# A change to a kernel

A Trainium2 kernel in raw Bass. Each change is traced through the code before it is run; then its result is given, and at the end why.

## The inputs

From the reference program:

~~~python
kernel_name = 'mk_audio_tower_d2_tok_audfeat512_r4_c654dd'
~~~

The reference program's inputs, by name, type and shape:

~~~text
x: float32 [16, 256, 64]
L0_tok_W: float32 [128, 320]
L0_tok_b: float32 [128]
L0_tok_gamma: float32 [128]
L0_tok_beta: float32 [128]
L0_attn_Wq: float32 [128, 128]
L0_attn_Wk: float32 [128, 128]
L0_attn_Wv: float32 [128, 128]
L0_attn_Wo: float32 [128, 128]
L0_attn_lq1: float32 [8]
L0_attn_lk1: float32 [8]
L0_attn_lq2: float32 [8]
L0_attn_lk2: float32 [8]
L0_attn_subln_w: float32 [16]
L0_attn_n1_w: float32 [128]
L0_attn_n1_b: float32 [128]
L0_attn_n2_w: float32 [128]
L0_attn_n2_b: float32 [128]
L0_attn_mln1_w: float32 [128]
L0_attn_mln1_b: float32 [128]
L0_attn_mW1: float32 [512, 128]
L0_attn_mb1: float32 [512]
L0_attn_mln2_w: float32 [512]
L0_attn_mln2_b: float32 [512]
L0_attn_mW2: float32 [128, 512]
L0_attn_mb2: float32 [128]
L0_ffn_ln1_g: float32 [128]
L0_ffn_ln1_b: float32 [128]
L0_ffn_wq: float32 [128, 128]
L0_ffn_wk: float32 [128, 128]
L0_ffn_wv: float32 [128, 128]
L0_ffn_wo: float32 [128, 128]
L0_ffn_ln2_g: float32 [128]
L0_ffn_ln2_b: float32 [128]
L0_ffn_wr: float32 [128, 64]
L0_ffn_w1: float32 [64, 128, 512]
L0_ffn_b1: float32 [64, 512]
L0_ffn_w2: float32 [64, 512, 128]
L0_ffn_b2: float32 [64, 128]
L1_attn_Wl: float32 [16, 128, 128]
L1_attn_bl: float32 [16, 128]
L1_attn_Wq: float32 [16, 128, 32]
L1_attn_Wk: float32 [16, 128, 32]
L1_attn_Wv: float32 [16, 128, 32]
L1_attn_Wo: float32 [128, 512]
L1_attn_bo: float32 [128]
L1_ffn_gate_w: float32 [128, 16]
L1_ffn_gate_b: float32 [16]
L1_ffn_w1: float32 [16, 128, 256]
L1_ffn_b1: float32 [16, 256]
L1_ffn_w2: float32 [16, 256, 128]
L1_ffn_b2: float32 [16, 128]
L1_ffn_gamma: float32 [16, 128]
L1_ffn_beta: float32 [16, 128]
~~~

## The kernel

This version passes the check below. Parts that the changes do not touch are left out, as marked.

~~~python
import numpy as np
import concourse.bass as bass
from concourse import mybir
from contextlib import ExitStack
F32 = mybir.dt.float32
BF16 = mybir.dt.bfloat16
U32 = mybir.dt.uint32
I32 = mybir.dt.int32
ALU = mybir.AluOpType
ACT = mybir.ActivationFunctionType
AX = mybir.AxisListType
P = 128
BATCH, FRAMES, CH = 16, 256, 64
CONTEXT = 5
SEQ = FRAMES - (CONTEXT - 1)
WIN = CONTEXT * CH
D = 128
TOK = SEQ // 2
TILES = 4
PAIR = TILES * TOK
ROUNDS = BATCH // 2
N_TOKENS = BATCH * SEQ
EPS = 1e-5
H0, HD0 = 16, 8
V0, VD0 = 8, 16
LAMBDA_INIT = 0.8 - 0.6 * float(np.exp(-0.3 * 0))
MLP = 512
H1, HD1 = 8, 16
E0, F0 = 64, 512
TOP = 2
CAP = 2 * (N_TOKENS * TOP // E0)
H2, HD2 = 16, 32
E1, F1 = 16, 256
EXPERTS_A_ROUND = 2
C_ROUNDS = E0 // EXPERTS_A_ROUND
DROPPED = 1 << 15
MASKED = -1e30
NC_F = MLP // P
ZERO_ROWS = 16
assert CAP == SEQ and LAMBDA_INIT > 0
PHASE_ROUNDS = {"S": 1, "A": ROUNDS, "B": ROUNDS, "C": C_ROUNDS, "D": ROUNDS}
class Signal:
    def __init__(self, sem, growth):
        self.sem, self.growth, self.start = sem, growth, {}
        total = 0
        for phase, rounds in PHASE_ROUNDS.items():
            self.start[phase] = total
            total += rounds * growth.get(phase, 0)
    def value(self, phase, i, n):
        base = self.start[phase] + n
        return i * self.growth.get(phase, 0) + base
def build(nc, T, out):
    with ExitStack() as ctx:
        build_in(nc, T, out, ctx)
def build_in(nc, T, out, ctx):
    def sb(name, shape, dt=F32):
        return ctx.enter_context(nc.sbuf_tensor(name, shape, dt))
    def part(of, at, shape):
        size = int(np.prod(shape[1:]))
        ap = of[0:shape[0], at:at + size]
        if len(shape) == 2:
            return ap
        names = "abc"[:len(shape) - 1]
        return ap.rearrange(f"p ({' '.join(names)}) -> p {' '.join(names)}", **dict(zip(names, shape[1:])))
    def parts(of, at, *shapes):
        found = []
        for shape in shapes:
            found.append(part(of, at, shape))
            at += int(np.prod(shape[1:]))
        assert at <= of.shape[1], at
        return found
    def signal(name, **growth):
        return Signal(ctx.enter_context(nc.semaphore(name)), growth)
    slot_x = nc.dram_tensor("slot_x", [E0 * CAP, D], F32, kind="Internal").ap()
    slot_y = nc.dram_tensor("slot_y", [E0 * CAP, D], F32, kind="Internal").ap()
    psS = [ctx.enter_context(nc.psum_tensor(f"psS{j}", [P, 512], F32)) for j in range(4)]
    psT = [ctx.enter_context(nc.psum_tensor(f"psT{j}", [P, 512], F32)) for j in range(2)]
    psO = ctx.enter_context(nc.psum_tensor("psO", [P, 512], F32))
    psG = ctx.enter_context(nc.psum_tensor("psG", [P, 512], F32))
    psPV = [psO, psG]
    LATE = 7232
    arena = sb("arena", [P, LATE + 2 * E1 * D])
    y_all = sb("y_all", [P, E1 * F1])
    ident = sb("ident", [P, P])
    before = sb("before", [P, P])
    ones = sb("ones", [P, P])
# ... lines 87 to 127 left out
    b1t = sb("b1t", [P, NC_F, E0])
# ... lines 129 to 146 left out
    bn_m = sb("bn_m", [P, 1])
    bn_c = sb("bn_c", [P, 1])
    hx_all = sb("hx_all", [TOK, ROUNDS * TILES * D])
    gates_all = sb("gates_all", [TOK, ROUNDS * TILES * TOP])
    slots_all = sb("slots_all", [TOK, ROUNDS * TILES * TOP], U32)
    hT = sb("hT", [P, PAIR])
    h = sb("h", [TOK, TILES, D])
    u = sb("u", [TOK, TILES, D])
    n_ = sb("n_", [TOK, TILES, D])
    m_ = sb("m_", [TOK, TILES, D])
    h1 = sb("h1", [TOK, TILES, D])
    xT = sb("xT", [P, PAIR])
    qT = sb("qT", [P, 4, PAIR])
    kT = sb("kT", [P, 4, PAIR])
    big, sq = qT, kT
    v17 = sb("v17", [TOK, TILES, 8, 17])
    head_rows = sb("head_rows", [P, 4])
    k_head = [sb(f"k_head{j}", [P, SEQ]) for j in range(4)]
    nmax = sb("nmax", [TOK, 4, 2])
# ... lines 166 to 191 left out
    pos_e = sb("pos_e", [TOK, TILES, E0])
    carry = sb("carry", [TOK, E0])
    pos_h = sb("pos_h", [TOK, TILES, TOP, E0])
    pos = sb("pos", [TOK, TILES * TOP])
    keep = sb("keep", [TOK, TILES * TOP])
    slot_f = sb("slot_f", [TOK, TILES * TOP])
    drop_f = sb("drop_f", [TOK, TILES * TOP])
    slot_s = sb("slot_s", [TOK, TILES * TOP])
    slot_l = sb("slot_l", [TOK, TILES * TOP])
    slot_u = sb("slot_u", [TOK, TILES * TOP], U32)
    x2 = sb("x2", [TOK, TILES, D])
    in_flight = [parts(arena, s * LATE // 2, [P, F0], [P, NC_F, D], [1, D], [TOK, 2, D], [P, CAP], [P, NC_F, CAP], [TOK, 2, D])
                 for s in range(2)]
    we1, we2, be2, xe, xeT, he, ye = zip(*in_flight)
    v33, gy, hm0, hm1, nrm0, nrm1, nrg, acc = parts(
        arena, 0, [TOK, TILES, H2, HD2 + 1], [TOK, TILES * TOP, D], [P, 2, PAIR], [P, 2, PAIR], [TOK, TILES, D],
        [TOK, TILES, D], [TOK, TILES, D], [TOK, TILES, D])
    hm, nrm = (hm0, hm1), (nrm0, nrm1)
    slot_c = sb("slot_c", [TOK, TILES * TOP], U32)
    gate_c = sb("gate_c", [TOK, TILES * TOP])
    hot1 = sb("hot1", [TOK, TILES, TOP, E1])
    comb2 = sb("comb2", [TOK, TILES, TOP, E1])
    comb = sb("comb", [TOK, TILES, E1])
# ... lines 215 to 221 left out
    LN_B, LN_D = 7, 2
    FM_B, FM_D = 6, 2
    HEADS_B, HEADS_D = 2 * (H0 + H1), 2 * H2
    loaded = signal("loaded", S=0)
    loaded_e = signal("loaded_e", S=0)
# ... lines 227 to 282 left out
    x2_ready = signal("x2_ready", B=1)
    route_psum = signal("route_psum", B=1)
    top_diff = signal("top_diff", B=1, D=1)
    top_exp = signal("top_exp", B=1, D=1)
    hot_ready = signal("hot_ready", B=1)
    rank_psum = signal("rank_psum", B=1)
    slots_ready = signal("slots_ready", B=1)
    scattered = signal("scattered", B=16 * TILES * TOP)
    N = EXPERTS_A_ROUND
    ew_in = [signal(f"ew_in{s}", C=16 * 4) for s in range(2)]
    xe_psum = signal("xe_psum", C=N)
    xe_T = signal("xe_T", C=N)
    eu_psum = signal("eu_psum", C=2 * N)
    eu_act = signal("eu_act", C=2 * N)
    ed_psum = [signal(f"ed_psum{s}", C=1) for s in range(2)]
    ye_ready = signal("ye_ready", C=N)
    ye_out = [signal(f"ye_out{s}", C=16) for s in range(2)]
    idx_ready = signal("idx_ready", D=1)
    gathered = signal("gathered", D=16 * TILES * TOP)
    cat_psum = signal("cat_psum", D=4)
    cat_T = signal("cat_T", D=4)
    gate_psum = signal("gate_psum", D=1)
    comb_ready = signal("comb_ready", D=1)
    combT_psum = signal("combT_psum", D=1)
    combT_ready = signal("combT_ready", D=1)
    beta_psum = signal("beta_psum", D=1)
# ... lines 309 to 322 left out
    def hold(eng, sig, phase, i, n):
        eng.wait_ge(sig.sem, sig.value(phase, i, n))
    def hold_apart(eng, sig, phase, i, n):
        name = str(eng.engine)
        if name not in due:
            due[name] = eng.alloc_register(f"due_{len(due)}")
        eng.reg_mov(due[name], sig.value(phase, i, n))
        eng.wait_ge(ready.sem, 1)
        eng.wait_ge(sig.sem, due[name])
    def bc(ap, axis, shape):
        return ap.unsqueeze(axis).broadcast_to(shape)
    tile = lambda t: slice(t * TOK, (t + 1) * TOK)
    def column(name):
        return T[name].rearrange("(p o) -> p o", o=1)
# ... lines 337 to 356 left out
    expert_loads = [
        (w1e[:, :, :], T["L1_ffn_w1"].rearrange("e d f -> d e f")),
        (w2e[:, :, :, :].rearrange("p e c d -> p (e c) d"), T["L1_ffn_w2"].rearrange("e (c p) d -> p (e c) d", p=P)),
        (gamma_b[:, :, :].rearrange("p e d -> p (e d)"), T["L1_ffn_gamma"].rearrange("e d -> (e d)").partition_broadcast(TOK)),
        (beta_e[:, :], T["L1_ffn_beta"]),
        (b2_row1[:, :, :].rearrange("o e d -> o (e d)"), T["L1_ffn_b2"].rearrange("(o e) d -> o (e d)", o=1)),
    ]
    def heads(ap, n, hd):
        return ap.rearrange("p (n d) -> p n d", d=hd)
# ... lines 366 to 378 left out
    RING = 4
    N_TURNS = len(turns)
# ... lines 381 to 383 left out
    def take_turned(eng, copy, phase, i, off, m, causal_):
        hold(eng, turned, phase, i, off + m + 1)
        if m >= 2:
            hold(eng, mixed, phase, i, off + m - 1)
        if causal_:
            copy(eng, probT[m % 2][:, 0:SEQ], psT[m % 2][0:TOK, 0:SEQ])
            copy(eng, probT[m % 2][:, SEQ + TOK:2 * SEQ], psT[m % 2][0:TOK, SEQ + TOK:2 * SEQ]).then_inc(taken[m % 2].sem, 1)
        else:
            copy(eng, probT[m % 2][:, :], psT[m % 2][0:TOK, 0:2 * SEQ]).then_inc(taken[m % 2].sem, 1)
    def gates(dve, v, phase, i, link):
        hold(dve, top_exp, phase, i, 1)
        link(phase, i, v.tensor_scalar(den[:, :], ex[:, :], 1.0, None, ALU.add))
        link(phase, i, v.reciprocal(gate[:, :, 0], den[:, :]))
        link(phase, i, v.tensor_tensor(gate[:, :, 1], ex[:, :], gate[:, :, 0], ALU.mult))
    CONSTS = 3 + 3 + 6 + 1 + 4 + 1
    CLEARS = E0 * CAP // (126 * ZERO_ROWS)
    block = ctx.enter_context(nc.Block())
    @block.sync
    def _(sp):
        for dst, src in loads:
            sp.dma_start(dst, src, allow_slow_non_contiguous=True).then_inc(loaded.sem, 16)
        sp.wait_ge(const_made.sem, CONSTS)
        rows = slot_x.rearrange("(n p r) d -> n p (r d)", p=126, r=ZERO_ROWS)
        for n in range(rows.shape[0]):
            sp.dma_start(rows[n], zero_t[:, :]).then_inc(cleared.sem, 16)
        with sp.Fori(0, ROUNDS) as i:
            hold_apart(sp, win_psum, "A", i, 0)
            for b in range(2):
                for half in range(2):
                    src = bass.AP(T["x"].tensor, (i * 2 + b) * (FRAMES * CH) + half * TOK * CH,
                                  [[CH, TOK], [1, WIN]])
                    sp.dma_start(xw[:, 2 * b + half, :], src).then_inc(win_in.sem, 16)
        sp.wait_ge(scattered.sem, scattered.value("C", 0, 0))
        sp.wait_ge(round_done.sem, round_done.value("C", 0, 0))
        for dst, src in expert_loads:
            sp.dma_start(dst, src, allow_slow_non_contiguous=True).then_inc(loaded_e.sem, 16)
        with sp.Fori(0, C_ROUNDS) as i:
            for s in range(2):
                e = i * 2 + s
                hold_apart(sp, ed_psum[s], "C", i, 0)
                sp.dma_start(xe[s][:, :, :], bass.AP(slot_x.tensor, e * (CAP * D), [[D, TOK], [TOK * D, 2], [1, D]])).then_inc(ew_in[s].sem, 16)
                sp.dma_start(we1[s][:, :], bass.AP(T["L0_ffn_w1"].tensor, e * (D * F0), [[F0, P], [1, F0]])).then_inc(ew_in[s].sem, 16)
                sp.dma_start(we2[s][:, :, :], bass.AP(T["L0_ffn_w2"].tensor, e * (D * F0), [[D, P], [P * D, NC_F], [1, D]])).then_inc(ew_in[s].sem, 16)
                sp.dma_start(be2[s][:, :], bass.AP(T["L0_ffn_b2"].tensor, e * D, [[D, 1], [1, D]])).then_inc(ew_in[s].sem, 16)
        with sp.Fori(0, ROUNDS) as i:
            hold_apart(sp, me_acc, "D", i, E1)
            sp.dma_start(bass.AP(out.tensor, i * (PAIR * D), [[D, TOK], [TOK * D, TILES], [1, D]]),
                         acc[:, :, :]).then_inc(stored.sem, 16)
        sp.wait_ge(stored.sem, 16 * ROUNDS)
    @block.gpsimd
    def _(pool):
        g = nc.gpsimd
        g.memset(ident[:, :], 0.0).then_inc(const_made.sem, 1)
        g.memset(before[:, :], 1.0).then_inc(const_made.sem, 1)
        g.memset(causal[:, :], 0.0).then_inc(const_made.sem, 1)
        pool.wait_ge(const_made.sem, 3)
        g.affine_select(out=ident[:, :], in_=ident[:, :], compare_op=ALU.not_equal, fill=1.0, base=0,
                        pattern=[[-1, P]], channel_multiplier=1).then_inc(const_made.sem, 1)
        g.affine_select(out=before[:, :], in_=before[:, :], compare_op=ALU.is_gt, fill=0.0, base=0,
                        pattern=[[1, P]], channel_multiplier=-1).then_inc(const_made.sem, 1)
        g.affine_select(out=causal[:, :], in_=causal[:, :], compare_op=ALU.is_ge, fill=MASKED, base=0,
                        pattern=[[-1, TOK]], channel_multiplier=1).then_inc(const_made.sem, 1)
        g.memset(ones[:, :], 1.0).then_inc(const_made.sem, 1)
        g.memset(frac[:, :], 1.0 / MLP).then_inc(const_made.sem, 1)
        g.memset(eps_t[:, :], EPS).then_inc(const_made.sem, 1)
        g.memset(mhalf[:, :], -0.5).then_inc(const_made.sem, 1)
        g.memset(zero_t[:, :], 0.0).then_inc(const_made.sem, 1)
        g.memset(carry[:, :], 0.0).then_inc(const_made.sem, 1)
        g.iota(iota_i[:, :], pattern=[[1, E0]], base=0, channel_multiplier=0).then_inc(const_made.sem, 1)
        for w in (wq0, wk0, wq1, wk1):
            g.memset(w[:, :, :], 0.0).then_inc(const_made.sem, 1)
        g.memset(v17[:, :, :, VD0:VD0 + 1], 1.0).then_inc(const_made.sem, 1)
        pool.wait_ge(bn_link.sem, 1)
        g.tensor_tensor(bn_e[:, :], bn_mv[:, 1:2], eps_t[:, 0:1], ALU.add).then_inc(bn_pool.sem, 1)
        pool.wait_ge(bn_pool.sem, 1)
        g.tensor_tensor(bn_r[:, :], bn_e[:, :], mhalf[:, 0:1], ALU.pow).then_inc(bn_pool.sem, 1)
        def rstd(phase, i, k, n, src, e_sig, mid, r_sig, dst, given):
            hold_apart(pool, given, phase, i, k + 1)
            g.tensor_tensor(mid, src, eps_t[0:TOK, 0:n], ALU.add).then_inc(e_sig.sem, 1)
            hold_apart(pool, e_sig, phase, i, k + 1)
            g.tensor_tensor(dst, mid, mhalf[0:TOK, 0:n], ALU.pow).then_inc(r_sig.sem, 1)
        def norm(phase, i, k):
            rstd(phase, i, k, TILES, ln_mv[:, :, 1], ln_eps, ln_e[:, :], ln_rstd, ln_r[:, :], ln_aggr)
        with pool.Fori(0, ROUNDS) as i:
# ... lines 468 to 473 left out
            for k in range(4, LN_B):
                norm("B", i, k)
            pool.wait_ge(cleared.sem, 16 * CLEARS)
            hold_apart(pool, slots_ready, "B", i, 1)
            for t in range(TILES):
                for k in range(TOP):
                    c = t * TOP + k
                    g.indirect_dma_start(out=slot_x, out_offset=bass.IndirectOffsetOnAxis(ap=slot_u[:, c:c + 1], axis=0),
                                         in_=x2[:, t, :], in_offset=None, bounds_check=E0 * CAP - 1,
                                         oob_is_err=False).then_inc(scattered.sem, 16)
        with pool.Fori(0, C_ROUNDS) as i:
            for s in range(2):
                hold_apart(pool, ye_ready, "C", i, s + 1)
                g.dma_start(bass.AP(slot_y.tensor, (i * 2 + s) * (CAP * D), [[D, TOK], [TOK * D, 2], [1, D]]),
                            ye[s][:, :, :]).then_inc(ye_out[s].sem, 16)
        for s in range(2):
            pool.wait_ge(ye_out[s].sem, 16 * C_ROUNDS)
        with pool.Fori(0, ROUNDS) as i:
            hold_apart(pool, idx_ready, "D", i, 1)
            for c in range(TILES * TOP):
                g.indirect_dma_start(out=gy[:, c, :], out_offset=None, in_=slot_y,
                                     in_offset=bass.IndirectOffsetOnAxis(ap=slot_c[:, c:c + 1], axis=0),
                                     bounds_check=E0 * CAP - 1, oob_is_err=False).then_inc(gathered.sem, 16)
            norm("D", i, 0)
            norm("D", i, 1)
            def scale(e):
                s = e % 2
                rstd("D", i, e, TILES, e_mv[s][:, :, 1], me_e, e_e[:, :], me_r, e_r[:, :], me_var)
                hold_apart(pool, me_r, "D", i, e + 1)
                g.tensor_tensor(e_s[s][:, :], e_r[:, :], comb[:, :, e], ALU.mult).then_inc(me_scale.sem, 1)
# ... lines 504 to 514 left out
    def _(act):
        a = nc.scalar
        act.wait_ge(prep_done.sem, STEP_VBB)
        a.activation(lam_e[:, :], lam_s[:, :], ACT.Exp).then_inc(prep_act.sem, 1)
        act.wait_ge(ready.sem, 1)
        with act.Fori(0, ROUNDS) as i:
            hold_apart(act, conv_psum, "A", i, 1)
            a.activation(y_all[:, bass.ds(i * PAIR, PAIR)], psG[:, 0:PAIR], ACT.Relu,
                         bias=colv["L0_tok_b"][:, :]).then_inc(y_ready.sem, 1)
        def feature_major(phase, i, k, weight, bias):
            hold(act, fm_psum, phase, i, k + 1)
            more = {}
            if weight is not None:
                more["scale"] = weight[:, :]
            if bias is not None:
                more["bias"] = bias[:, :]
            a.activation(xT[:, :], psG[:, 0:PAIR], ACT.Identity, **more).then_inc(fm_ready.sem, 1)
        def queries(phase, i, k, groups, scale, bias):
            for g in range(groups):
                hold(act, q_psum, phase, i, k + g + 1)
                more = {"bias": bias[:, g:g + 1]} if bias is not None else {}
                a.activation(qT[:, g, :], psS[g][:, 0:PAIR], ACT.Identity, scale=scale, **more).then_inc(q_ready.sem, 1)
        def attention(phase, i, off, steps, causal_):
            for m in range(steps + 1):
# ... lines 539 to 547 left out
                if m >= 1 and (m - 1) % 2 == 1:
                    take(act, phase, i, off, m - 1, causal_)
        def take_copy(eng, dst, src):
            return nc.scalar.copy(dst, src) if eng is act else nc.vector.tensor_copy(dst, src)
        def take(eng, phase, i, off, m, causal_):
            take_turned(eng, take_copy, phase, i, off, m, causal_)
        act.wait_ge(bn_ready.sem, 1)
        with act.Fori(0, ROUNDS) as i:
            hold_apart(act, round_done, "B", i, 0)
            a.activation(hT[:, :], y_all[:, bass.ds(i * PAIR, PAIR)], ACT.Identity,
                         bias=bn_c[:, :], scale=bn_s[:, :]).then_inc(hT_ready.sem, 1)
            feature_major("B", i, 0, colv["L0_attn_n1_w"], colv["L0_attn_n1_b"])
            queries("B", i, 0, 4, HD0 ** -0.5, None)
# ... lines 561 to 563 left out
            for c in range(NC_F):
                hold(act, up_psum, "B", i, c + 1)
                a.activation(big[:, c, :], psS[c][:, 0:PAIR], ACT.Gelu,
                             bias=colc["L0_attn_mb1"][:, c:c + 1]).then_inc(up_act.sem, 1)
            feature_major("B", i, 3, colv["L0_ffn_ln1_g"], colv["L0_ffn_ln1_b"])
            queries("B", i, 4, 2, HD1 ** -0.5, None)
            attention("B", i, 2 * H0, 2 * H1, False)
            feature_major("B", i, 4, None, None)
            feature_major("B", i, 5, None, None)
            hold(act, top_diff, "B", i, 1)
            a.activation(ex[:, :], dlt[:, :], ACT.Exp).then_inc(top_exp.sem, 1)
        with act.Fori(0, C_ROUNDS) as i:
            for s in range(2):
                for half in range(2):
                    if half == 0:
                        hold(act, ed_psum[s], "C", i, 0)
                    hold_apart(act, eu_psum, "C", i, 2 * s + half + 1)
                    for q in range(2):
                        c = 2 * half + q
                        last = a.activation(he[s][:, c, :], psS[2 * s + half][:, q * 256:q * 256 + CAP], ACT.Gelu_apprx_tanh,
                                            bias=b1t[:, c, bass.ds(i * 2 + s, 1)])
                    last.then_inc(eu_act.sem, 1)
        with act.Fori(0, ROUNDS) as i:
            feature_major("D", i, 0, None, None)
            queries("D", i, 0, 4, 1.0, qb2)
            attention("D", i, 0, 2 * H2, True)
            for c in range(4):
                hold(act, cat_psum, "D", i, c + 1)
                a.copy(big[:, c, :], psS[c][:, 0:PAIR]).then_inc(cat_T.sem, 1)
            feature_major("D", i, 1, None, None)
            hold(act, top_diff, "D", i, 1)
            a.activation(ex[:, :], dlt[:, :], ACT.Exp).then_inc(top_exp.sem, 1)
            for e in range(E1):
                s = e % 2
                for c in range(2):
# ... lines 599 to 601 left out
                    a.activation(hm[s][:, c, :], psS[2 * s + c][:, 0:PAIR], ACT.Gelu,
                                 bias=b1e[:, c, e:e + 1]).then_inc(mu_act.sem, 1)
    @block.vector
    def _(dve):
        v = nc.vector
        count = [0]
        def step(ins):
            count[0] += 1
            ins.then_inc(dve_link.sem, 1)
            dve.wait_ge(dve_link.sem, count[0])
        dve.wait_ge(const_made.sem, CONSTS)
        dve.wait_ge(loaded.sem, 16 * len(loads))
        v.tensor_copy(iota_f[:, :], iota_i[:, :])
        v.tensor_reduce(head_rows[:, :], ident[:, :].rearrange("p (j r) -> p j r", j=4), AX.X, ALU.add)
# ... lines 616 to 619 left out
        for w, src in ((wq1, nat_fq), (wk1, nat_fk)):
# ... lines 621 to 624 left out
        for k, (src, dst, hd) in enumerate(turns):
            dve.wait_ge(prep_psum.sem, k + 1)
            rows, cols = src.shape[1], src.shape[0]
            ps = psS[k % RING][0:rows, 0:cols]
            v.tensor_copy(dst, ps if hd is None else heads(ps, cols // hd, hd)).then_inc(prep_done.sem, 1)
        dve.wait_ge(prep_done.sem, N_TURNS)
        for c in range(NC_F):
# ... lines 632 to 634 left out
        dve.wait_ge(prep_pool.sem, 1)
        v.tensor_tensor(w2m[:, :, 0:D], w2w[:, :, :], bc(psS[0][:, 0:D], 1, [P, NC_F, D]), ALU.subtract).then_inc(prep_done.sem, 1)
        dve.wait_ge(prep_psum.sem, STEP_B2)
        v.tensor_tensor(b2m_row[:, :], psS[1][0:1, 0:D], mb2_row[:, :], ALU.add).then_inc(prep_done.sem, 1)
# ... lines 639 to 645 left out
        for k, dst in ((STEP_QB, qb2), (STEP_KB, kb2)):
            dve.wait_ge(prep_psum.sem, k + 0)
            v.tensor_copy(dst[:, :], psT[0 if dst is qb2 else 1][:, 0:4]).then_inc(prep_done.sem, 1)
        dve.wait_ge(prep_psum.sem, STEP_VB)
        v.tensor_copy(vb_row[:, :], psO[0:1, :]).then_inc(prep_done.sem, 1)
        dve.wait_ge(prep_psum.sem, STEP_VBB)
        v.tensor_copy(vb2[:, :], psG[0:TOK, :]).then_inc(prep_done.sem, 1)
        dve.wait_ge(prep_act.sem, 1)
        step(v.tensor_tensor(lam_s[:, 0:1], lam_e[:, 1:2], lam_e[:, 0:1], ALU.subtract))
        v.tensor_scalar(neg_lam[:, :], lam_s[:, 0:1], -LAMBDA_INIT, None, ALU.add).then_inc(ready.sem, 1)
        with dve.Fori(0, ROUNDS) as i:
# ... lines 657 to 662 left out
            hold_apart(dve, y_ready, "A", i, 1)
            v.bn_stats(y_stats[:, bass.ds(i * 6, 6)], y_all[:, bass.ds(i * PAIR, PAIR)]).then_inc(y_counted.sem, 1)
        dve.wait_ge(y_counted.sem, ROUNDS)
        v.bn_aggr(bn_mv[:, :], y_stats[:, :]).then_inc(bn_link.sem, 1)
# ... lines 667 to 673 left out
        def link(phase, i, ins):
            done[0] += 1
            ins.then_inc(chain.sem, 1)
            hold_apart(dve, chain, phase, i, done[0])
        def chain_ends(phase):
            assert done[0] == chain.growth[phase], (phase, done[0])
            done[0] = 0
        def norm(phase, i, k, src, dst):
            for t in range(TILES):
                last = v.bn_stats(ln_st[:, t, :], src[t])
# ... lines 684 to 693 left out
        def tiles(x):
            return [x[:, t, :] for t in range(TILES)]
        def keys(phase, i, k, groups, bias):
            for g in range(groups):
                hold(dve, k_psum, phase, i, k + g + 1)
                src = psS[g][:, 0:PAIR]
                ins = v.tensor_copy(kT[:, g, :], src) if bias is None else v.tensor_scalar(kT[:, g, :], src, bias[:, g:g + 1], None, ALU.add)
                ins.then_inc(k_ready.sem, 1)
        def attention(phase, i, off, H, vd, o, causal_, k_ready_n):
            steps = 2 * H
            group0 = off // 4
            def mask(m):
                b, n = m // H, m % H
                if m >= 4:
                    hold(dve, scored, phase, i, off + m - 3)
                v.tensor_scalar(k_head[m % 4][:, :], kT[:, n // 4, b * SEQ:(b + 1) * SEQ], head_rows[:, n % 4:n % 4 + 1], None,
                                ALU.mult).then_inc(k_masked.sem, 1)
            def maximum(m):
                hold(dve, scored, phase, i, off + m + 1)
                s = psS[m % 4]
                if causal_:
                    v.tensor_reduce(nmax[:, m % 4, 0:1], s[0:TOK, 0:TOK], AX.X, ALU.max, negate=True)
                    v.tensor_reduce(nmax[:, m % 4, 1:2], s[0:TOK, 256:256 + SEQ], AX.X, ALU.max, negate=True).then_inc(maxed.sem, 1)
                else:
                    v.tensor_reduce(nmax[:, m % 4, :], s[0:TOK, :].rearrange("p (t k) -> p t k", t=2)[:, :, 0:SEQ],
                                    AX.X, ALU.max, negate=True).then_inc(maxed.sem, 1)
            def divide(m):
                gr = m // 4
                hold(dve, mixed, phase, i, off + m + 1)
                ps = psPV[gr % 2][0:TOK, 0:8 * (vd + 1)].rearrange("p (n t d) -> p n t d", n=4, t=2)
                rd = rden[:, gr % 2, :].rearrange("p (n t) -> p n t", n=4)
                v.reciprocal(rd, ps[:, :, :, vd]).then_inc(recip.sem, 1)
                hold(dve, recip, phase, i, group0 + gr + 1)
                b, n0 = m // H, m % H - 3
                dst = o[:, 2 * b:2 * b + 2, n0 * vd:(n0 + 4) * vd].rearrange("p t (n d) -> p n t d", n=4)
                v.tensor_tensor(dst, ps[:, :, :, 0:vd], bc(rd, 3, [TOK, 4, 2, vd]), ALU.mult).then_inc(normed.sem, 1)
            hold(dve, k_ready, phase, i, k_ready_n)
            for m in range(4):
# ... lines 732 to 744 left out
        with dve.Fori(0, ROUNDS) as i:
# ... lines 746 to 751 left out
            hold(dve, v_psum, "B", i, 1)
            v.tensor_copy(v17[:, :, :, 0:VD0], psG[0:TOK, :].rearrange("p (t n d) -> p t n d", t=TILES, d=VD0)).then_inc(v_ready.sem, 1)
            o0 = o_all[:, :, 0:H0 * VD0]
            attention("B", i, 0, H0, VD0, o_all, False, 4)
# ... lines 756 to 792 left out
            hold(dve, v_psum, "B", i, 2)
            v.tensor_copy(v17[:, :, :, 0:HD1], psG[0:TOK, :].rearrange("p (t n d) -> p t n d", t=TILES, d=HD1)).then_inc(v_ready.sem, 1)
            attention("B", i, 2 * H0, H1, HD1, n_, False, 6)
            hold(dve, proj_psum, "B", i, 2)
# ... lines 797 to 826 left out
            v.tensor_scalar(keep[:, :], pos[:, :], float(CAP), None, ALU.is_lt)
            link("B", i, v.scalar_tensor_tensor(slot_f[:, :], ix8, float(CAP), pos[:, :], ALU.mult, ALU.add))
            link("B", i, v.tensor_scalar(drop_f[:, :], keep[:, :], -float(DROPPED), float(DROPPED), ALU.mult, ALU.add))
            link("B", i, v.tensor_tensor(slot_s[:, :], slot_f[:, :], drop_f[:, :], ALU.add))
            v.tensor_copy(slot_u[:, :], slot_s[:, :]).then_inc(slots_ready.sem, 1)
            link("B", i, v.tensor_tensor(slot_l[:, :], slot_f[:, :], slot_l[:, :], ALU.min))
            v.tensor_copy(slots_all[:, bass.ds(i * (TILES * TOP), TILES * TOP)], slot_l[:, :])
            v.tensor_tensor(gates_all[:, bass.ds(i * (TILES * TOP), TILES * TOP)], gate[:, :, :].rearrange("p t k -> p (t k)"),
                            keep[:, :], ALU.mult).then_inc(round_done.sem, 1)
            chain_ends("B")
        with dve.Fori(0, C_ROUNDS) as i:
            for s in range(2):
                hold(dve, xe_psum, "C", i, s + 1)
                v.tensor_copy(xeT[s][:, :], psG[:, s * 256:s * 256 + CAP]).then_inc(xe_T.sem, 1)
            for s in range(2):
                hold(dve, ed_psum[s], "C", i, 1)
                hold(dve, ye_out[s], "C", i, 0)
                v.tensor_copy(ye[s][:, :, :], psT[s][0:TOK, 0:2 * D].rearrange("p (t d) -> p t d", t=2)).then_inc(ye_ready.sem, 1)
        v.memset(v33[:, :, :, HD2:HD2 + 1], 1.0)
        with dve.Fori(0, ROUNDS) as i:
            hold_apart(dve, round_done, "D", i, 0)
            v.tensor_copy(slot_c[:, :], slots_all[:, bass.ds(i * (TILES * TOP), TILES * TOP)]).then_inc(idx_ready.sem, 1)
            v.tensor_copy(gate_c[:, :], gates_all[:, bass.ds(i * (TILES * TOP), TILES * TOP)])
            link("D", i, v.tensor_copy(h[:, :, :].rearrange("p t d -> p (t d)"), hx_all[:, bass.ds(i * (TILES * D), TILES * D)]))
            hold(dve, gathered, "D", i, 16 * TILES * TOP)
            for k in range(TOP):
                for t in range(TILES):
# ... lines 854 to 856 left out
            norm("D", i, 0, tiles(h), u)
# ... lines 858 to 864 left out
            link("D", i, v.tensor_tensor(h[:, :, :], h[:, :, :], psG[0:TOK, :].rearrange("p (t d) -> p t d", t=TILES), ALU.add))
            link("D", i, v.tensor_tensor(h[:, :, :], h[:, :, :], bc(rowb["L1_attn_bo"][:, :], 1, [TOK, TILES, D]), ALU.add))
            norm("D", i, 1, tiles(h), u)
            hold(dve, gate_psum, "D", i, 1)
            link("D", i, v.tensor_tensor(s16[:, :, :], psT[0][0:TOK, 0:TILES * E1].rearrange("p (t e) -> p t e", t=TILES),
                                         bc(rowb["L1_ffn_gate_b"][:, :], 1, [TOK, TILES, E1]), ALU.add))
# ... lines 871 to 877 left out
            link("D", i, v.tensor_copy(ixf[:, :, :], ix[:, :, 0:TOP]))
            pairs = [TOK, TILES * TOP, E1]
            link("D", i, v.tensor_tensor(hot1[:, :, :, :].rearrange("p t k e -> p (t k) e"), bc(iota_f[0:TOK, 0:E1], 1, pairs),
                                         bc(ixf[:, :, :].rearrange("p t k -> p (t k)"), 2, pairs), ALU.is_equal))
            gates(dve, v, "D", i, link)
            link("D", i, v.tensor_tensor(comb2[:, :, :, :].rearrange("p t k e -> p (t k) e"), hot1[:, :, :, :].rearrange("p t k e -> p (t k) e"),
                                         bc(gate[:, :, :].rearrange("p t k -> p (t k)"), 2, pairs), ALU.mult))
            v.tensor_tensor(comb[:, :, :], comb2[:, :, 0, :], comb2[:, :, 1, :], ALU.add).then_inc(comb_ready.sem, 1)
            hold(dve, combT_psum, "D", i, 1)
            v.tensor_copy(combT[:, :], psT[1][0:E1, 0:PAIR]).then_inc(combT_ready.sem, 1)
            hold(dve, beta_psum, "D", i, 1)
            hold(dve, stored, "D", i, 0)
            v.tensor_tensor(acc[:, :, :], h[:, :, :], psG[0:TOK, :].rearrange("p (t d) -> p t d", t=TILES), ALU.add).then_inc(acc_ready.sem, 1)
            def stats(e):
                s = e % 2
                if e >= 2:
                    hold(dve, me_scale, "D", i, e - 1)
                hold(dve, md_psum, "D", i, e + 1)
                for t in range(TILES):
                    last = v.bn_stats(e_st[s][:, t, :], psT[s][0:TOK, t * D:(t + 1) * D])
                last.then_inc(me_stats.sem, 1)
                hold_apart(dve, me_stats, "D", i, e + 1)
                for t in range(TILES):
                    last = v.bn_aggr(e_mv[s][:, t, :], e_st[s][:, t, :])
                last.then_inc(me_var.sem, 1)
# ... lines 903 to 918 left out
    def _(pe):
        mmul = nc.tensor.matmul
        pe.wait_ge(const_made.sem, CONSTS)
        pe.wait_ge(loaded.sem, 16 * len(loads))
        for k, (src, dst, hd) in enumerate(turns):
            rows, cols = src.shape[1], src.shape[0]
            if k >= RING:
                pe.wait_ge(prep_done.sem, k - RING + 1)
            nc.tensor.transpose(psS[k % RING][0:rows, 0:cols], src, ident[0:cols, 0:cols]).then_inc(prep_psum.sem, 1)
        pe.wait_ge(prep_done.sem, N_TURNS)
        pe.wait_ge(prep_pool.sem, 1)
# ... lines 930 to 935 left out
        pe.wait_ge(prep_done.sem, STEP_B2)
        mmul(psS[2][0:TOK, 0:D], ones[0:1, 0:TOK], b2m_row[:, :], start=True, stop=True).then_inc(prep_psum.sem, 1)
        for n in range(H2):
            pe.wait_ge(prep_done.sem, max(STEP_B2B, STEP_QKV + n - RING))
# ... lines 940 to 950 left out
        pe.wait_ge(prep_done.sem, STEP_VB)
        mmul(psG[0:TOK, :], ones[0:1, 0:TOK], vb_row[:, :], start=True, stop=True).then_inc(prep_psum.sem, 1)
        pe.wait_ge(ready.sem, 1)
        with pe.Fori(0, ROUNDS) as i:
# ... lines 955 to 966 left out
            last.then_inc(conv_psum.sem, 1)
        def turn_to_features(phase, i, src):
            for t in range(TILES):
                last = nc.tensor.transpose(psG[:, tile(t)], src[:, t, :], ident[0:TOK, 0:TOK])
            last.then_inc(fm_psum.sem, 1)
        def project(phase, i, k, groups, wq, wk, v_tiles):
            for g in range(groups):
                mmul(psS[g][:, 0:PAIR], wq[g], xT[:, :], start=True, stop=True).then_inc(q_psum.sem, 1)
            v_tiles()
            for g in range(groups):
                hold(pe, q_ready, phase, i, k + g + 1)
                mmul(psS[g][:, 0:PAIR], wk[g], xT[:, :], start=True, stop=True).then_inc(k_psum.sem, 1)
        def attention(phase, i, off, H, hd, vd, v_of, causal_, heads_a_value):
            steps = 2 * H
# ... lines 981 to 994 left out
            def turn(m):
                hold(pe, probs, phase, i, off + m + 1)
                if m >= 2:
                    hold(pe, taken[m % 2], phase, i, (off + m) // 2)
                for c in range(2):
                    for t in range(2):
                        if causal_ and t < c:
                            continue
                        last = nc.tensor.transpose(psT[m % 2][0:TOK, c * SEQ + t * TOK:c * SEQ + (t + 1) * TOK],
                                                   prob[m % 2][:, t, c * TOK:(c + 1) * TOK], ident[0:TOK, 0:TOK])
                last.then_inc(turned.sem, 1)
            def mix(m):
                b, n = m // H, m % H
                hold(pe, taken[m % 2], phase, i, (off + m) // 2 + 1)
                if m % 4 == 0 and m >= 8:
                    hold(pe, normed, phase, i, (off + m) // 4 - 1)
                for t in range(2):
                    last_c = 0 if causal_ and t == 0 else 1
                    at = ((n % 4) * 2 + t) * (vd + 1)
                    for c in range(last_c + 1):
                        last = mmul(psPV[(m // 4) % 2][0:TOK, at:at + vd + 1], probT[m % 2][:, c * SEQ + t * TOK:c * SEQ + (t + 1) * TOK],
                                    v_of(2 * b + c, n // heads_a_value), start=c == 0, stop=c == last_c)
                last.then_inc(mixed.sem, 1)
# ... lines 1018 to 1026 left out
        def v_small(phase, i, k, w):
            for t in range(TILES):
                last = mmul(psG[0:TOK, t * D:(t + 1) * D], xT[:, tile(t)], w[:, :], start=True, stop=True)
            last.then_inc(v_psum.sem, 1)
        def out_projection(w):
            for t in range(TILES):
                last = mmul(psS[0][0:TOK, t * D:(t + 1) * D], xT[:, tile(t)], w[:, :], start=True, stop=True)
            last.then_inc(proj_psum.sem, 1)
        with pe.Fori(0, ROUNDS) as i:
# ... lines 1036 to 1054 left out
            for c in range(NC_F):
                mmul(psS[c][:, 0:PAIR], w1m[:, c * P:(c + 1) * P], xT[:, :], start=True, stop=True).then_inc(up_psum.sem, 1)
            hold(pe, up_act, "B", i, NC_F)
            for t in range(TILES):
# ... lines 1059 to 1083 left out
            hold(pe, hot_ready, "B", i, 1)
            for t in range(TILES):
                for t2 in range(t + 1):
                    lhs = before if t2 == t else ones
                    mmul(psT[0][0:TOK, t * E0:(t + 1) * E0], lhs[0:TOK, 0:TOK], hots[:, t2, :], start=t2 == 0, stop=t2 == t)
            for t in range(TILES):
                last = mmul(psT[1][0:TOK, 0:E0], ones[0:TOK, 0:TOK], hots[:, t, :], start=t == 0, stop=t == TILES - 1)
            last.then_inc(rank_psum.sem, 1)
        pe.wait_ge(round_done.sem, round_done.value("C", 0, 0))
        with pe.Fori(0, C_ROUNDS) as i:
            def rows_to_features(s):
                hold(pe, ew_in[s], "C", i, 16 * 4)
                hold(pe, xe_T, "C", i, s)
                for t in range(2):
                    last = nc.tensor.transpose(psG[:, s * 256 + t * TOK:s * 256 + (t + 1) * TOK], xe[s][:, t, :], ident[0:TOK, 0:TOK])
                last.then_inc(xe_psum.sem, 1)
            def up(s):
                hold(pe, xe_T, "C", i, s + 1)
                hold(pe, eu_act, "C", i, 2 * s)
                for c in range(NC_F):
                    last = mmul(psS[2 * s + c // 2][:, (c % 2) * 256:(c % 2) * 256 + CAP], we1[s][:, c * P:(c + 1) * P], xeT[s][:, :],
                                start=True, stop=True)
                    if c % 2:
                        last.then_inc(eu_psum.sem, 1)
            def down(s):
                hold(pe, eu_act, "C", i, 2 * s + 2)
                hold(pe, ye_ready, "C", i, s)
                for t in range(2):
                    for c in range(NC_F):
                        mmul(psT[s][0:TOK, t * D:(t + 1) * D], he[s][:, c, tile(t)], we2[s][:, c, :], start=c == 0, stop=False)
                    last = mmul(psT[s][0:TOK, t * D:(t + 1) * D], ones[0:1, 0:TOK], be2[s][:, :], start=False, stop=True)
                last.then_inc(ed_psum[s].sem, 1)
            rows_to_features(0)
            rows_to_features(1)
            up(0)
            up(1)
            down(0)
            down(1)
        pe.wait_ge(loaded_e.sem, 16 * len(expert_loads))
        with pe.Fori(0, ROUNDS) as i:
            hold(pe, round_done, "D", i, 0)
            hold(pe, ln_out, "D", i, 1)
            turn_to_features("D", i, u)
            hold(pe, fm_ready, "D", i, 1)
            def v_wide():
                for t, ps in enumerate((psT[0], psT[1], psO, psG)):
                    mmul(ps[0:TOK, :], xT[:, tile(t)], wv2[:, :], start=True, stop=True).then_inc(v_psum.sem, 1)
            project("D", i, 0, 4, [wq2[:, g * P:(g + 1) * P] for g in range(4)], [wk2[:, g * P:(g + 1) * P] for g in range(4)], v_wide)
            hold(pe, k_ready, "D", i, 4)
# ... lines 1133 to 1140 left out
            for t in range(TILES):
                for c in range(4):
                    last = mmul(psG[0:TOK, t * D:(t + 1) * D], big[:, c, tile(t)], wo2[:, c, :], start=c == 0, stop=c == 3)
            last.then_inc(proj_psum.sem, 1)
            hold(pe, ln_out, "D", i, 2)
            turn_to_features("D", i, u)
            hold(pe, fm_ready, "D", i, 2)
            for t in range(TILES):
                last = mmul(psT[0][0:TOK, t * E1:(t + 1) * E1], xT[:, tile(t)], gate_w[:, :], start=True, stop=True)
            last.then_inc(gate_psum.sem, 1)
            hold(pe, comb_ready, "D", i, 1)
            for t in range(TILES):
                last = nc.tensor.transpose(psT[1][0:E1, tile(t)], comb[:, t, :], ident[0:TOK, 0:TOK])
            last.then_inc(combT_psum.sem, 1)
            hold(pe, combT_ready, "D", i, 1)
            for t in range(TILES):
                last = mmul(psG[0:TOK, t * D:(t + 1) * D], combT[:, tile(t)], beta_e[:, :], start=True, stop=True)
            last.then_inc(beta_psum.sem, 1)
            def up(e):
                s = e % 2
                for c in range(2):
                    if e >= 2:
                        hold(pe, mu_act, "D", i, 2 * (e - 2) + c + 1)
                    mmul(psS[2 * s + c][:, 0:PAIR], w1e[:, e, c * P:(c + 1) * P], xT[:, :], start=True, stop=True).then_inc(mu_psum.sem, 1)
            def down(e):
                s = e % 2
                hold(pe, mu_act, "D", i, 2 * e + 2)
                if e >= 2:
                    hold(pe, me_norm, "D", i, e - 1)
                for t in range(TILES):
                    for c in range(2):
                        mmul(psT[s][0:TOK, t * D:(t + 1) * D], hm[s][:, c, tile(t)], w2e[:, e, c, :], start=c == 0, stop=False)
                    last = mmul(psT[s][0:TOK, t * D:(t + 1) * D], ones[0:1, 0:TOK], b2_row1[:, e, :], start=False, stop=True)
                last.then_inc(md_psum.sem, 1)
# ... lines 1175 to 1179 left out
_OUT = (BATCH, SEQ, D)
def kernel(**inputs):
# ... lines 1182 to 1187 left out
    for name, value in inputs.items():
        a = _np.ascontiguousarray(value)
        arrays["in_" + name] = a
        handles[name] = nc.dram_tensor("in_" + name, a.shape, _mybir.dt.from_np(a.dtype), kind="ExternalInput").ap()
    result = nc.dram_tensor("result", _OUT, _mybir.dt.float32, kind="ExternalOutput").ap()
# ... lines 1193 to 1196 left out
~~~

## The check

Each version is built for the chip and then run in the instruction-level simulator with its race detector on. The run must end, and the outputs must be finite and agree with the reference within bounds. A version can fail by a data race, a semaphore race, a deadlock, NaN or inf, wrong values, a read of memory that it has not written, or a refusal by the build. The simulator fills memory that was never written with NaN and refuses most reads of bytes that still belong to an earlier tile.

## Change 1, to the kernel above

~~~diff
--- before.py
+++ after.py
@@ -31,7 +31,7 @@
 CAP = 2 * (N_TOKENS * TOP // E0)
 H2, HD2 = 16, 32
 E1, F1 = 16, 256
-EXPERTS_A_ROUND = 2
+EXPERTS_A_ROUND = 4
 C_ROUNDS = E0 // EXPERTS_A_ROUND
 DROPPED = 1 << 15
 MASKED = -1e30
@@ -153,7 +153,6 @@
     h = sb("h", [TOK, TILES, D])
     u = sb("u", [TOK, TILES, D])
     n_ = sb("n_", [TOK, TILES, D])
-    m_ = sb("m_", [TOK, TILES, D])
     h1 = sb("h1", [TOK, TILES, D])
     xT = sb("xT", [P, PAIR])
     qT = sb("qT", [P, 4, PAIR])
@@ -200,9 +199,13 @@
     slot_l = sb("slot_l", [TOK, TILES * TOP])
     slot_u = sb("slot_u", [TOK, TILES * TOP], U32)
     x2 = sb("x2", [TOK, TILES, D])
-    in_flight = [parts(arena, s * LATE // 2, [P, F0], [P, NC_F, D], [1, D], [TOK, 2, D], [P, CAP], [P, NC_F, CAP], [TOK, 2, D])
-                 for s in range(2)]
-    we1, we2, be2, xe, xeT, he, ye = zip(*in_flight)
+    SETS = EXPERTS_A_ROUND
+    SET = 2 * F0 + D + 2 * D
+    loads_in_flight = [parts(arena, s * SET, [P, F0], [P, NC_F, D], [1, D], [TOK, 2, D]) for s in range(SETS)]
+    we1, we2, be2, xe = zip(*loads_in_flight)
+    xeT0, xeT1, ye0, ye1 = parts(arena, SETS * SET, [P, CAP], [P, CAP], [TOK, 2, D], [TOK, 2, D])
+    xeT, ye = (xeT0, xeT1), (ye0, ye1)
+    he = [x[:, :, 0:CAP] for x in (qT, kT)]
     v33, gy, hm0, hm1, nrm0, nrm1, nrg, acc = parts(
         arena, 0, [TOK, TILES, H2, HD2 + 1], [TOK, TILES * TOP, D], [P, 2, PAIR], [P, 2, PAIR], [TOK, TILES, D],
         [TOK, TILES, D], [TOK, TILES, D], [TOK, TILES, D])
@@ -289,14 +292,14 @@
     slots_ready = signal("slots_ready", B=1)
     scattered = signal("scattered", B=16 * TILES * TOP)
     N = EXPERTS_A_ROUND
-    ew_in = [signal(f"ew_in{s}", C=16 * 4) for s in range(2)]
-    xe_psum = signal("xe_psum", C=N)
-    xe_T = signal("xe_T", C=N)
-    eu_psum = signal("eu_psum", C=2 * N)
-    eu_act = signal("eu_act", C=2 * N)
-    ed_psum = [signal(f"ed_psum{s}", C=1) for s in range(2)]
-    ye_ready = signal("ye_ready", C=N)
-    ye_out = [signal(f"ye_out{s}", C=16) for s in range(2)]
+    ew_in = [signal(f"ew_in{s}", C=16 * 4) for s in range(N)]
+    xe_psum = [signal(f"xe_psum{s}", C=N // 2) for s in range(2)]
+    xe_T = [signal(f"xe_T{s}", C=N // 2) for s in range(2)]
+    eu_psum = [signal(f"eu_psum{s}", C=N) for s in range(2)]
+    eu_act = [signal(f"eu_act{s}", C=N) for s in range(2)]
+    ed_psum = [signal(f"ed_psum{s}", C=1) for s in range(N)]
+    ye_ready = [signal(f"ye_ready{s}", C=N // 2) for s in range(2)]
+    ye_out = [signal(f"ye_out{s}", C=16 * N // 2) for s in range(2)]
     idx_ready = signal("idx_ready", D=1)
     gathered = signal("gathered", D=16 * TILES * TOP)
     cat_psum = signal("cat_psum", D=4)
@@ -415,16 +418,16 @@
                     sp.dma_start(xw[:, 2 * b + half, :], src).then_inc(win_in.sem, 16)
         sp.wait_ge(scattered.sem, scattered.value("C", 0, 0))
         sp.wait_ge(round_done.sem, round_done.value("C", 0, 0))
-        for dst, src in expert_loads:
-            sp.dma_start(dst, src, allow_slow_non_contiguous=True).then_inc(loaded_e.sem, 16)
         with sp.Fori(0, C_ROUNDS) as i:
-            for s in range(2):
-                e = i * 2 + s
+            for s in range(N):
+                e = i * N + s
                 hold_apart(sp, ed_psum[s], "C", i, 0)
                 sp.dma_start(xe[s][:, :, :], bass.AP(slot_x.tensor, e * (CAP * D), [[D, TOK], [TOK * D, 2], [1, D]])).then_inc(ew_in[s].sem, 16)
                 sp.dma_start(we1[s][:, :], bass.AP(T["L0_ffn_w1"].tensor, e * (D * F0), [[F0, P], [1, F0]])).then_inc(ew_in[s].sem, 16)
                 sp.dma_start(we2[s][:, :, :], bass.AP(T["L0_ffn_w2"].tensor, e * (D * F0), [[D, P], [P * D, NC_F], [1, D]])).then_inc(ew_in[s].sem, 16)
                 sp.dma_start(be2[s][:, :], bass.AP(T["L0_ffn_b2"].tensor, e * D, [[D, 1], [1, D]])).then_inc(ew_in[s].sem, 16)
+        for dst, src in expert_loads:
+            sp.dma_start(dst, src, allow_slow_non_contiguous=True).then_inc(loaded_e.sem, 16)
         with sp.Fori(0, ROUNDS) as i:
             hold_apart(sp, me_acc, "D", i, E1)
             sp.dma_start(bass.AP(out.tensor, i * (PAIR * D), [[D, TOK], [TOK * D, TILES], [1, D]]),
@@ -482,12 +485,13 @@
                                          in_=x2[:, t, :], in_offset=None, bounds_check=E0 * CAP - 1,
                                          oob_is_err=False).then_inc(scattered.sem, 16)
         with pool.Fori(0, C_ROUNDS) as i:
-            for s in range(2):
-                hold_apart(pool, ye_ready, "C", i, s + 1)
-                g.dma_start(bass.AP(slot_y.tensor, (i * 2 + s) * (CAP * D), [[D, TOK], [TOK * D, 2], [1, D]]),
-                            ye[s][:, :, :]).then_inc(ye_out[s].sem, 16)
-        for s in range(2):
-            pool.wait_ge(ye_out[s].sem, 16 * C_ROUNDS)
+            for s in range(N):
+                p, q = s % 2, s // 2
+                hold_apart(pool, ye_ready[p], "C", i, q + 1)
+                g.dma_start(bass.AP(slot_y.tensor, (i * N + s) * (CAP * D), [[D, TOK], [TOK * D, 2], [1, D]]),
+                            ye[p][:, :, :]).then_inc(ye_out[p].sem, 16)
+        for p in range(2):
+            pool.wait_ge(ye_out[p].sem, 16 * E0 // 2)
         with pool.Fori(0, ROUNDS) as i:
             hold_apart(pool, idx_ready, "D", i, 1)
             for c in range(TILES * TOP):
@@ -573,16 +577,18 @@
             hold(act, top_diff, "B", i, 1)
             a.activation(ex[:, :], dlt[:, :], ACT.Exp).then_inc(top_exp.sem, 1)
         with act.Fori(0, C_ROUNDS) as i:
-            for s in range(2):
+            for s in range(N):
+                p, q = s % 2, s // 2
+                if q:
+                    hold(act, ed_psum[s - 2], "C", i, 1)
+                else:
+                    hold(act, ed_psum[s + N - 2], "C", i, 0)
                 for half in range(2):
-                    if half == 0:
-                        hold(act, ed_psum[s], "C", i, 0)
-                    hold_apart(act, eu_psum, "C", i, 2 * s + half + 1)
-                    for q in range(2):
-                        c = 2 * half + q
-                        last = a.activation(he[s][:, c, :], psS[2 * s + half][:, q * 256:q * 256 + CAP], ACT.Gelu_apprx_tanh,
-                                            bias=b1t[:, c, bass.ds(i * 2 + s, 1)])
-                    last.then_inc(eu_act.sem, 1)
+                    hold_apart(act, eu_psum[p], "C", i, 2 * q + half + 1)
+                    for c in (2 * half, 2 * half + 1):
+                        last = a.activation(he[p][:, c, :], psS[2 * p + half][:, (c % 2) * 256:(c % 2) * 256 + CAP], ACT.Gelu_apprx_tanh,
+                                            bias=b1t[:, c, bass.ds(i * N + s, 1)])
+                    last.then_inc(eu_act[p].sem, 1)
         with act.Fori(0, ROUNDS) as i:
             feature_major("D", i, 0, None, None)
             queries("D", i, 0, 4, 1.0, qb2)
@@ -834,14 +840,23 @@
             v.tensor_tensor(gates_all[:, bass.ds(i * (TILES * TOP), TILES * TOP)], gate[:, :, :].rearrange("p t k -> p (t k)"),
                             keep[:, :], ALU.mult).then_inc(round_done.sem, 1)
             chain_ends("B")
-        with dve.Fori(0, C_ROUNDS) as i:
-            for s in range(2):
-                hold(dve, xe_psum, "C", i, s + 1)
-                v.tensor_copy(xeT[s][:, :], psG[:, s * 256:s * 256 + CAP]).then_inc(xe_T.sem, 1)
-            for s in range(2):
+        def rows_turned(i, s):
+            p, q = s % 2, s // 2
+            hold(dve, xe_psum[p], "C", i, q + 1)
+            v.tensor_copy(xeT[p][:, :], psG[:, p * 256:p * 256 + CAP]).then_inc(xe_T[p].sem, 1)
+        def expert_steps(i, ahead):
+            for s in range(N):
+                if s + 2 < N or ahead:
+                    rows_turned(i, s + 2)
+                p, q = s % 2, s // 2
                 hold(dve, ed_psum[s], "C", i, 1)
-                hold(dve, ye_out[s], "C", i, 0)
-                v.tensor_copy(ye[s][:, :, :], psT[s][0:TOK, 0:2 * D].rearrange("p (t d) -> p t d", t=2)).then_inc(ye_ready.sem, 1)
+                hold(dve, ye_out[p], "C", i, 16 * q)
+                v.tensor_copy(ye[p][:, :, :], psT[p][0:TOK, 0:2 * D].rearrange("p (t d) -> p t d", t=2)).then_inc(ye_ready[p].sem, 1)
+        rows_turned(0, 0)
+        rows_turned(0, 1)
+        with dve.Fori(0, C_ROUNDS - 1) as i:
+            expert_steps(i, True)
+        expert_steps(C_ROUNDS - 1, False)
         v.memset(v33[:, :, :, HD2:HD2 + 1], 1.0)
         with dve.Fori(0, ROUNDS) as i:
             hold_apart(dve, round_done, "D", i, 0)
@@ -1090,36 +1105,47 @@
                 last = mmul(psT[1][0:TOK, 0:E0], ones[0:TOK, 0:TOK], hots[:, t, :], start=t == 0, stop=t == TILES - 1)
             last.then_inc(rank_psum.sem, 1)
         pe.wait_ge(round_done.sem, round_done.value("C", 0, 0))
-        with pe.Fori(0, C_ROUNDS) as i:
-            def rows_to_features(s):
+        def rows_to_features(i, s):
+            p, q = s % 2, s // 2
+            if s < N:
                 hold(pe, ew_in[s], "C", i, 16 * 4)
-                hold(pe, xe_T, "C", i, s)
-                for t in range(2):
-                    last = nc.tensor.transpose(psG[:, s * 256 + t * TOK:s * 256 + (t + 1) * TOK], xe[s][:, t, :], ident[0:TOK, 0:TOK])
-                last.then_inc(xe_psum.sem, 1)
-            def up(s):
-                hold(pe, xe_T, "C", i, s + 1)
-                hold(pe, eu_act, "C", i, 2 * s)
+            else:
+                hold(pe, ew_in[s - N], "C", i, 2 * 16 * 4)
+            hold(pe, xe_T[p], "C", i, q)
+            for t in range(2):
+                last = nc.tensor.transpose(psG[:, p * 256 + t * TOK:p * 256 + (t + 1) * TOK], xe[s % N][:, t, :], ident[0:TOK, 0:TOK])
+            last.then_inc(xe_psum[p].sem, 1)
+        def expert_up(i, s):
+            p, q = s % 2, s // 2
+            hold(pe, xe_T[p], "C", i, q + 1)
+            for half in range(2):
+                hold(pe, eu_act[p], "C", i, 2 * q)
+                for c in (2 * half, 2 * half + 1):
+                    last = mmul(psS[2 * p + half][:, (c % 2) * 256:(c % 2) * 256 + CAP], we1[s % N][:, c * P:(c + 1) * P], xeT[p][:, :],
+                                start=True, stop=True)
+                last.then_inc(eu_psum[p].sem, 1)
+        def expert_down(i, s):
+            p, q = s % 2, s // 2
+            hold(pe, eu_act[p], "C", i, 2 * q + 2)
+            hold(pe, ye_ready[p], "C", i, q)
+            for t in range(2):
                 for c in range(NC_F):
-                    last = mmul(psS[2 * s + c // 2][:, (c % 2) * 256:(c % 2) * 256 + CAP], we1[s][:, c * P:(c + 1) * P], xeT[s][:, :],
-                                start=True, stop=True)
-                    if c % 2:
-                        last.then_inc(eu_psum.sem, 1)
-            def down(s):
-                hold(pe, eu_act, "C", i, 2 * s + 2)
-                hold(pe, ye_ready, "C", i, s)
-                for t in range(2):
-                    for c in range(NC_F):
-                        mmul(psT[s][0:TOK, t * D:(t + 1) * D], he[s][:, c, tile(t)], we2[s][:, c, :], start=c == 0, stop=False)
-                    last = mmul(psT[s][0:TOK, t * D:(t + 1) * D], ones[0:1, 0:TOK], be2[s][:, :], start=False, stop=True)
-                last.then_inc(ed_psum[s].sem, 1)
-            rows_to_features(0)
-            rows_to_features(1)
-            up(0)
-            up(1)
-            down(0)
-            down(1)
-        pe.wait_ge(loaded_e.sem, 16 * len(expert_loads))
+                    mmul(psT[p][0:TOK, t * D:(t + 1) * D], he[p][:, c, tile(t)], we2[s][:, c, :], start=c == 0, stop=False)
+                last = mmul(psT[p][0:TOK, t * D:(t + 1) * D], ones[0:1, 0:TOK], be2[s][:, :], start=False, stop=True)
+            last.then_inc(ed_psum[s].sem, 1)
+        def expert_round(i, ahead):
+            for s in range(N):
+                if s + 2 < N or ahead:
+                    rows_to_features(i, s + 2)
+                if s + 1 < N or ahead:
+                    expert_up(i, s + 1)
+                expert_down(i, s)
+        rows_to_features(0, 0)
+        rows_to_features(0, 1)
+        expert_up(0, 0)
+        with pe.Fori(0, C_ROUNDS - 1) as i:
+            expert_round(i, True)
+        expert_round(C_ROUNDS - 1, False)
         with pe.Fori(0, ROUNDS) as i:
             hold(pe, round_done, "D", i, 0)
             hold(pe, ln_out, "D", i, 1)
@@ -1149,6 +1175,7 @@
                 last = mmul(psT[0][0:TOK, t * E1:(t + 1) * E1], xT[:, tile(t)], gate_w[:, :], start=True, stop=True)
             last.then_inc(gate_psum.sem, 1)
             hold(pe, comb_ready, "D", i, 1)
+            pe.wait_ge(loaded_e.sem, 16 * len(expert_loads))
             for t in range(TILES):
                 last = nc.tensor.transpose(psT[1][0:E1, tile(t)], comb[:, t, :], ident[0:TOK, 0:TOK])
             last.then_inc(combT_psum.sem, 1)
~~~

### Trace

1. The hunks in the diff's order:
- `EXPERTS_A_ROUND` goes from 2 to 4, so `C_ROUNDS` = 16.
- `m_` is dropped.
- The arena is recut into four load sets plus `xeT` and `ye` pairs, and `he` becomes views of `qT` and `kT`.
- C signals are split by set or by parity p.
- SP loads four sets a round, and `expert_loads` moves behind that loop.
- Pool stores `ye[p]` and waits at the end for `16 * E0 // 2`.
- ACT is indexed by p and q.
- DVE is pipelined through `rows_turned` and `expert_steps`.
- PE is pipelined through `rows_to_features`, `expert_up` and `expert_down`, on banks psG, psS and psT.
- The `loaded_e` wait moves in front of the combT transposes.

2. Sizes. CAP = 2*(4032*2//64) = 252. SET = 1024+128+256 = 1408, and each `parts` call uses 512+512+128+256 = 1408. Four sets end at 5632, the xeT pair at 6136 and the ye pair at 6648, below LATE = 7232. The arena has the same size and `m_` frees room. Whether an unseen line uses `m_` cannot be read here. `he[p]` is [128, 4, 252], and `tile(1)` ends at 252, so it is in bounds.

3. Could `he` in qT/kT destroy phase B data? ACT first writes after `hold_apart(act, eu_psum[p], ...)`. That follows PE's `pe.wait_ge(round_done.sem, ...)`, so DVE and PE have finished round 8 of B. In D, `queries` writes qT after q_psum, which PE issues behind all of C. DVE writes kT after k_psum in the same way. This is ordered.

4. Load sets. SP reloads set s in round i after ed_psum[s] ≥ i. PE at s=2 of round 0 calls `rows_to_features(0, 4)`, which waits ew_in[0] ≥ 128. That load needs ed_psum[0] ≥ 1, and `expert_down(0, 0)` was issued two steps before. At s=3, set 1 needs expert_down(0,1), also earlier. In round 14, s=3, the lookahead waits ew_in[1] ≥ 14*64+128 = 960 = 15*64+0, which is fifteen complete rounds' worth; round 15's load brings the total to 1024.

5. Correction of that last sum: 14*64 = 896, and 896+128 = 1024, which is sixteen loads of 64. So the wait asks for round 15's load, as intended. The final round calls with `ahead` False and looks no further than s=3.

6. ACT. For s=0 it waits ed_psum[2] ≥ i, the previous user of he[0]; for s=2 it waits ed_psum[0] ≥ i+1. eu_psum[p] grows by 4 a round, and the waits are 4i+1 to 4i+4. PE `expert_up` waits eu_act[p] ≥ 4i+2q, so both banks psS[2p], psS[2p+1] are drained before a rewrite. With s=4, q=2 the wait is 4i+4, and ACT reaches that at s=2 without needing later PE work. No cycle appears.

7. `ye` and psT. DVE waits ye_out[p] ≥ 32i+16q, so ye[p] has left before it is overwritten. PE waits ye_ready[p] ≥ 2i+q before psT[p]. Each p stores 32 times, 512 in all, equal to `16 * E0 // 2`. xeT[p] for expert s+2 is rewritten after xe_psum[p], whose transposes follow `expert_up` of expert s on PE. The Trainium skill's TensorE page says matmuls complete in program order, so the read is over.

8. psG. Both parities live in one 2 KiB bank: p=0 at columns 0 to 251, p=1 at 256 to 507. Does PE ever write one half while DVE reads the other? Before the change, `hold(pe, xe_T, "C", i, s)` with one shared xe_T gave xe_T ≥ 2i+1 for s=1. The second transpose therefore followed DVE's copy of the first half. The next round's s=0 waited for 2i, both earlier copies. Every access to the bank was in a chain.

9. The new line is `hold(pe, xe_T[p], "C", i, q)`. First trip: rows(0,0) waits xe_T[0] ≥ 0; rows(0,1) waits xe_T[1] ≥ 0 and ew_in[1] ≥ 64. Neither says anything of DVE's `rows_turned(0, 0)`, which reads psG columns 0 to 251 as soon as xe_psum[0] = 1. PE's transposes into columns 256 to 507 are unordered with that read. All 128 partitions take part on both sides, so bank and quadrants coincide.

10. Is it closed on later trips? In round 0, s=0, rows(0,2) waits xe_T[0] ≥ 1 only, while DVE's copy of expert 1 from columns 256 up is signalled on xe_T[1]. PE's wait for that is in `expert_up(0, 1)`, issued after rows(0,2). At s=1, rows(0,3) waits xe_T[1] ≥ 1, but the copy of expert 2 raises xe_T[0] to 2, awaited only in `expert_up(0, 2)` afterwards. In between, `expert_down(0, 0)` waits eu_act[0] ≥ 2 and ye_ready[0] ≥ 0, neither of which follows that copy. The same holds in a middle round and the last: each transpose precedes the wait that would cover the other half's copy.

11. The Trainium skill's PSUM page states that TensorE writing and VectorE reading one bank × quadrant at the same time collide even at disjoint columns, and asks for guards by bank × quadrant. DMA latency on ew_in[1] or the matmuls in between may separate them in time, but no semaphore does.

12. Arena at the start of D. DVE's v33 memset covers 0 to 2112 and follows ed_psum[3] of the last round, so PE reads are past. gy is gathered after Pool's ye_out waits and idx_ready. nrm and nrg overlap xeT and ye, and come later still behind `gathered`.

13. Moved `expert_loads`. beta_e, w1e, w2e and b2_row1 are read by printed PE code after the `loaded_e` wait. gamma_b's use is in left-out lines; what depends on md_psum is covered through PE. The destinations' own addresses are partly unseen.

14. Weighing. Counts, slots, capacity and deadlock checks close. The open place is psG: splitting xe_T by parity removed the chain that kept PE's transposes and DVE's copies of one bank apart, on every round. Such unordered same-bank accesses count as a data race. The remaining uncertainty is whether disjoint columns of one bank are reported. The forecast is a PSUM bank conflict on psG, first between rows(0,1) and `rows_turned(0, 0)`.

Verdict before the run: it fails with a data race (chance of passing: 36 in 100).

### Result

The version failed with a data race.

~~~text
PsumBankConflict: PSUM bank conflict (core 0): PE WRITE(psG) and the earlier DVE READ(psG) both use PSUM bank 7, partitions 0-31, and nothing orders them: the earlier instruction is DVE instruction #2495 and engine PE is only synchronized with DVE instructions through #2494.
Prior Instruction I-3100 : DVE TensorCopy wait:S[xe_psum0]>=1 out=[dt.float32@arena_set+5632:[[11328, 128], [1, 252]]] in=[dt.float32@psG_set:[[512, 128], [1, 252]]]  update:S[xe_T0]++1
Current Instruction I-5332 :  PE Matmult wait:S[xe_T1]>=0 out=[dt.float32@psG_set+256:[[512, 128], [1, 126]]] in=[dt.float32@ident_set:[[128, 126], [1, 126]], dt.float32@arena_set+2560:[[11328, 126], [1, 128]]] start_tensor_calc=True stop_tensor_calc=True is_transpose=True tile_size=(128, 128) tile_position=(0, 0) 
~~~

## Trying a fix

Steps 9 and 10 found it: `rows_turned(0, 0)`'s copy reads psG's first half into arena+5632, while `rows_to_features(0, 1)` writes psG+256 behind xe_T1 ≥ 0. Each transpose pair needs the preceding expert's copy, counted on `xe_T[1 - p]`, at q + p.

~~~diff
--- before.py
+++ after.py
@@ -1112,5 +1112,5 @@
             else:
                 hold(pe, ew_in[s - N], "C", i, 2 * 16 * 4)
-            hold(pe, xe_T[p], "C", i, q)
+            hold(pe, xe_T[1 - p], "C", i, q + p)
             for t in range(2):
                 last = nc.tensor.transpose(psG[:, p * 256 + t * TOK:p * 256 + (t + 1) * TOK], xe[s % N][:, t, :], ident[0:TOK, 0:TOK])
~~~

Expert s now waits for the copy of s-1; DVE's queue order puts the copy of s-2 before it, so the dropped wait is implied. Thresholds are 2i+q+p, zero for the first transpose. No cycle appears: DVE makes each awaited copy after results already issued by PE. psS and psT keep one reader behind full-bank waits. The main risk is another fault in left-out lines or phase D that the early stop hid. Chance of passing: 87 in 100.

The patched version passed the check.

The pass confirms that the chained thresholds are met and that no other fault shows in this check; the patched version was not run on a chip. The patch cures the fault on every trip. It gives up the overlap between PE's transposes into one half of psG and DVE's copy of the other, which the shared bank forbids. The parity split stays, and no other printed place needs mending.

## Why change 1 failed

The rule is the message's own, and the skill's PSUM page gives it too: accesses by two engines to one bank and partitions must be ordered, whichever columns they touch. Before the change one shared semaphore supplied that: `hold(pe, xe_T, "C", i, s)` counted the copies of both halves.

A chip is exposed too: that page measures TensorE writes overlapping VectorE reads of one bank × quadrant as `PSUM_COLLISION` with wrong data, disjoint columns included. Whether the two overlap in time here was not run.

The trace in hindsight. Step 9 decided it, and step 8 correctly names the old chain. Step 10 recounts correctly for later trips, which the failing run did not reach.

Step 4 is false in "14*64+128 = 960 = 15*64+0, which is fifteen complete rounds' worth": 896+128 = 1024, sixteen loads of 64. Step 5 corrects it, and nothing rests on it.

The doubt in step 14 whether disjoint columns are reported is settled: they are. The patched version bears out that the recut arena, the counts and the moved `expert_loads` hold in this check. Steps 2 and 13 left `m_` and the destinations' addresses to left-out lines. No second fault showed.

To carry over. When a semaphore shared by two users of one PSUM bank is split per user, check whether the old count also ordered one engine's accesses for one user against another engine's for the other; where they share a quadrant of the bank, disjoint columns do not replace that wait.
